# A change to a kernel

A Trainium2 kernel in Tile for eight cores. Each change is traced through the code before it is run; then its result is given, and at the end why.

## The inputs

From the reference program:

~~~python
kernel_name = 'mk_xattn_ffn_d1_seqx_r4_9a0e3e'
~~~

The reference program's inputs, by name, type and shape, before any split over the cores:

~~~text
x: bfloat16 [1, 2048, 256]
ctx_512: bfloat16 [1, 1601, 128]
L0_xattn_Wq: bfloat16 [256, 256]
L0_xattn_Wkv: bfloat16 [512, 128]
L0_xattn_Wo: bfloat16 [256, 256]
L0_ffn_kernel_router_DE: bfloat16 [256, 8]
L0_ffn_kernel_gating_EDF: bfloat16 [8, 256, 512]
L0_ffn_kernel_up_EDF: bfloat16 [8, 256, 512]
L0_ffn_kernel_down_EFD: bfloat16 [8, 512, 256]
~~~

## The kernel

This version passes the check below.

~~~python
import contextlib
import numpy as np
import concourse.bass as bass
from concourse import mybir
from concourse.masks import make_identity
from concourse.kernels.custom_comms.mesh import tile_mesh_allgather_device
F32 = mybir.dt.float32
BF = mybir.dt.bfloat16
ACT = mybir.ActivationFunctionType
ALU = mybir.AluOpType
T = 256
QB = 64
NB = T // QB
S = 1601
NJ = 12
E = 8
FF = 512
def input_shard_spec():
    return {"x": (None, ("core_a", "core_b", "hbm"), None)}
def _consts():
    c = np.zeros((128, 436), np.float32)
    p = np.arange(128)
    c[:, 0] = (p // 16) % 2 == 0
    c[:, 1] = (p // 16) % 2 == 1
    for h in range(8):
        c[:, 2 + h] = p // 16 == h
        c[:, 18 + 8 + h] = p // 16 == h
    for h in range(16):
        c[h, 34 + h % 2] = 1.0
        a = 164 + (h // 2) * 34 + (h % 2) * 17
        c[h, a:a + 17] = 1.0
    c[:, 36:164] = np.eye(128)
    return c
def kernel(tc, ins, outs):
    nc = tc.nc
    x_d = ins["x"][0]
    z_d = ins["ctx_512"][0]
    wq_d, wkv_d, wo_d = ins["L0_xattn_Wq"], ins["L0_xattn_Wkv"], ins["L0_xattn_Wo"]
    wr_d = ins["L0_ffn_kernel_router_DE"]
    wg_d, wu_d, wd_d = (ins["L0_ffn_kernel_gating_EDF"], ins["L0_ffn_kernel_up_EDF"],
                        ins["L0_ffn_kernel_down_EFD"])
    out_d = outs[0][0]
    const_d = nc.inline_tensor(_consts(), name="kconsts")
    with contextlib.ExitStack() as st:
        cp = st.enter_context(tc.sbuf_pool(name="cp", bufs=1))
        wk = st.enter_context(tc.sbuf_pool(name="wk", bufs=2))
        ptp = st.enter_context(tc.sbuf_pool(name="ptp", bufs=12))
        ps_s = st.enter_context(tc.psum_pool(name="ps_s", bufs=2))
        ps_o = st.enter_context(tc.psum_pool(name="ps_o", bufs=1))
        ps_g = st.enter_context(tc.psum_pool(name="ps_g", bufs=2))
        ps_m = st.enter_context(tc.psum_pool(name="ps_m", bufs=1))
        ET = mybir.EngineType
        st.enter_context(tc.manual_schedule(engines={ET.PE, ET.Activation, ET.DVE}))
        cst = cp.tile([128, 436], F32, name="cst")
        x_sb = cp.tile([128, 2, 256], BF, name="x_sb")
        z_sb = cp.tile([128, 13, 128], BF, name="z_sb")
        z64 = cp.tile([128, 128], BF, name="z64")
        wkv_sb = cp.tile([128, 4, 128], BF, name="wkv_sb")
        wq_sb = cp.tile([128, 2, 256], BF, name="wq_sb")
        wo_sb = cp.tile([128, 2, 256], BF, name="wo_sb")
        xr = x_d.rearrange("(t p) d -> p t d", p=128)
        wkvr = wkv_d.rearrange("(o p) l -> p o l", p=128)
        nc.sync.dma_start(out=x_sb[:, 0], in_=xr[:, 0])
        nc.scalar.dma_start(out=wkv_sb[:, 0], in_=wkvr[:, 0])
        nc.sync.dma_start(out=z_sb[:, 0:4, :], in_=z_d[0:512, :].rearrange("(p j) l -> p j l", p=128))
        nc.scalar.dma_start(out=wq_sb[:], in_=wq_d.rearrange("(o p) i -> p o i", p=128))
        nc.sync.dma_start(out=cst[:, 0:36], in_=const_d[:, 0:36])
        nc.sync.dma_start(out=z_sb[:, 4:12, :], in_=z_d[512:1536, :].rearrange("(p j) l -> p j l", p=128))
        nc.sync.dma_start(out=wkv_sb[:, 1:4], in_=wkvr[:, 1:4])
        nc.sync.dma_start(out=x_sb[:, 1], in_=xr[:, 1])
        nc.sync.dma_start(out=z64[0:64, :], in_=z_d[1536:1600, :])
        nc.sync.dma_start(out=z64[64:128, :], in_=z_d[1536:1600, :])
        nc.sync.dma_start(out=z_sb[0:1, 12, :], in_=z_d[1600:1601, :])
        nc.sync.dma_start(out=cst[:, 36:436], in_=const_d[:, 36:436])
        nc.sync.dma_start(out=wo_sb[:], in_=wo_d.rearrange("(o p) i -> p o i", p=128))
        x_res = cp.tile([64, NB, 256], BF, name="x_res")
        nc.sync.dma_start(out=x_res[:], in_=x_d.rearrange("(b p) d -> p b d", p=64))
        wr_b = cp.tile([128, 2, 8], BF, name="wr_b")
        nc.sync.dma_start(out=wr_b[:], in_=wr_d.rearrange("(k p) e -> p k e", p=128))
        wg = cp.tile([128, E, 2, FF], BF, name="wg")
        wu = cp.tile([128, E, 2, FF], BF, name="wu")
        wd = cp.tile([128, E, 4, 256], BF, name="wd")
        for e in range(E):
            nc.sync.dma_start(out=wg[:, e], in_=wg_d[e].rearrange("(k p) f -> p k f", p=128))
            nc.sync.dma_start(out=wu[:, e], in_=wu_d[e].rearrange("(k p) f -> p k f", p=128))
            nc.sync.dma_start(out=wd[:, e], in_=wd_d[e].rearrange("(f p) d -> p f d", p=128))
        zz = cp.tile([128, 512], BF, name="zz")
        nc.vector.memset(zz[:], 0.0)
        def warm(n, w=512):
            dum = ps_g.tile([128, 512], F32, name="dum", tag="g")
            for _ in range(n):
                nc.tensor.matmul(dum[:, 0:w], zz[:, 0:128], zz[:, 0:w])
        warm(5)
        tb = cp.tile([1, 1], F32, name="tb")
        nc.scalar.activation(tb[:], zz[0:1, 0:1], ACT.Exp)
        identb = cp.tile([128, 128], BF, name="identb")
        make_identity(nc, identb[:])
        ident = cst[:, 36:164]
        nhalf = cp.tile([128, 2], F32, name="nhalf")
        nc.gpsimd.memset(nhalf[:], -0.5)
        onesb = cp.tile([64, 128], BF, name="onesb")
        nc.gpsimd.memset(onesb[:], 1.0)
        V = cp.tile([128, NJ, 16, 17], BF, name="V")
        VL = cp.tile([128, 4, 2, 34], BF, name="VL")
        v1r = cp.tile([1, 16, 17], BF, name="v1r")
        def rstd_of(mv, n, w, out):
            ve = wk.tile([128, 2], F32, name="ve")
            nc.vector.tensor_scalar(ve[0:n, 0:w], mv, 1e-5, None, ALU.add)
            nc.gpsimd.tensor_tensor(out, ve[0:n, 0:w], nhalf[0:n, 0:w], ALU.pow)
        vcopy = nc.vector.tensor_copy
        acopy = nc.scalar.copy
        xn = cp.tile([128, 2, 256], BF, name="xn")
        ln = []
        for t in range(2):
            st1 = cp.tile([128, 6], F32, name=f"st1{t}")
            mv1 = cp.tile([128, 2], F32, name=f"mv1{t}")
            rs1 = cp.tile([128, 1], F32, name=f"rs1{t}")
            ln.append((st1, mv1, rs1))
        def ln_a(t):
            st1, mv1, rs1 = ln[t]
            nc.vector.bn_stats(st1[:], x_sb[:, t, :])
            nc.vector.bn_aggr(mv1[:], st1[:])
            rstd_of(mv1[:, 1:2], 128, 1, rs1[:])
        def ln_b(t):
            st1, mv1, rs1 = ln[t]
            nc.vector.tensor_scalar(xn[:, t, :], x_sb[:, t, :], mv1[:, 0:1], rs1[:], ALU.subtract, ALU.mult)
        wkvT = cp.tile([128, 512], BF, name="wkvT")
        wqT = cp.tile([128, 2, 256], BF, name="wqT")
        zT = cp.tile([128, 13 * 128], BF, name="zT")
        zT1 = cp.tile([128, 1], BF, name="zT1")
        KT = [cp.tile([128, 13 * 128], BF, name=f"KT{u}") for u in range(2)]
        K1 = [cp.tile([128, 1], F32, name=f"K1{u}") for u in range(2)]
        xnT = cp.tile([128, 2, 256], BF, name="xnT")
        Qp = [cp.tile([128, 2, T], BF, name=f"Qp{u}") for u in range(2)]
        Qz = [cp.tile([128, 4, 2, T], BF, name=f"Qz{u}") for u in range(2)]
        for u in range(2):
            nc.gpsimd.memset(Qz[u][:], 0.0)
        def ztrans(c, eng):
            pz = ps_g.tile([128, 512], BF, name="pz", tag="g")
            for i in range(4):
                nc.tensor.transpose(pz[:, i * 128:(i + 1) * 128], z_sb[:, 4 * c + i, :], identb[:])
            eng(zT[:, c * 512:(c + 1) * 512], pz[:])
        def kproj(u, c, eng):
            pk = ps_g.tile([128, 512], F32, name="pk", tag="g")
            nc.tensor.matmul(pk[:], wkvT[:, u * 128:(u + 1) * 128], zT[:, c * 512:(c + 1) * 512])
            eng(KT[u][:, c * 512:(c + 1) * 512], pk[:])
        def vproj(j0, eng):
            pv = ps_g.tile([128, 2, 256], F32, name="pv", tag="g")
            for i in range(2):
                nc.tensor.matmul(pv[:, i, :], zT[:, (j0 + i) * 128:(j0 + i + 1) * 128], wkvT[:, 256:512])
            eng(V[:, j0:j0 + 2, :, 0:16], pv[:].rearrange("p i (h d) -> p i h d", d=16))
        def xtrans(t):
            px = ps_g.tile([128, 2, 128], BF, name="px", tag="g")
            for k in range(2):
                nc.tensor.transpose(px[:, k, :], xn[:, t, k * 128:(k + 1) * 128], identb[:])
            vcopy(xnT[:, :, t * 128:(t + 1) * 128], px[:])
        def qproj(u, t, split):
            ts = slice(t * 128, (t + 1) * 128)
            pqq = ps_g.tile([128, 128], F32, name="pqq", tag="g")
            for k in range(2):
                nc.tensor.matmul(pqq[:], wqT[:, k, u * 128:(u + 1) * 128], xnT[:, k, ts],
                                 start=(k == 0), stop=(k == 1))
            nc.vector.tensor_scalar(Qp[u][:, 0, ts], pqq[:], cst[:, 0:1], None, ALU.mult)
            if split:
                nc.scalar.mul(Qp[u][:, 1, ts], pqq[:], cst[:, 1:2])
            else:
                nc.vector.tensor_scalar(Qp[u][:, 1, ts], pqq[:], cst[:, 1:2], None, ALU.mult)
            for g in range(4):
                rs = slice(32 * g, 32 * g + 32)
                nc.gpsimd.tensor_copy(Qz[u][rs, g, :, ts], Qp[u][rs, :, ts])
        ln_a(0)
        pw = ps_g.tile([128, 128], BF, name="pw", tag="g")
        nc.tensor.transpose(pw[:], wkv_sb[:, 0, :], identb[:])
        acopy(wkvT[:, 0:128], pw[:])
        warm(1)
        pz = ps_g.tile([128, 512], BF, name="pz0", tag="g")
        for i in range(4):
            nc.tensor.transpose(pz[:, i * 128:(i + 1) * 128], z_sb[:, i, :], identb[:])
        acopy(zT[:, 0:256], pz[:, 0:256])
        ln_b(0)
        vcopy(zT[:, 256:512], pz[:, 256:512])
        pq = ps_g.tile([128, 2, 256], BF, name="pq", tag="g")
        for k in range(2):
            for o in range(2):
                nc.tensor.transpose(pq[:, k, o * 128:(o + 1) * 128], wq_sb[:, o, k * 128:(k + 1) * 128], identb[:])
        vcopy(wqT[:], pq[:])
        xtrans(0)
        pk = ps_g.tile([128, 512], F32, name="pk0", tag="g")
        for i in range(2):
            nc.tensor.matmul(pk[:, 256 * i:256 * i + 256], wkvT[:, 0:128], zT[:, 256 * i:256 * i + 256])
        acopy(KT[0][:, 0:512], pk[:])
        qproj(0, 0, False)
        nc.gpsimd.memset(V[:, :, :, 16:17], 1.0)
        nc.gpsimd.memset(VL[:], 0.0)
        nc.gpsimd.memset(VL[0:64, :, 0, :].rearrange("p g (a c) -> p g a c", a=2)[:, :, :, 16:17], 1.0)
        nc.gpsimd.memset(VL[64:128, :, 1, :].rearrange("p g (a c) -> p g a c", a=2)[:, :, :, 16:17], 1.0)
        nc.gpsimd.memset(v1r[:], 1.0)
        wr = cp.tile([128, 2, 8], F32, name="wr")
        nc.gpsimd.tensor_copy(wr[:], wr_b[:])
        woT = cp.tile([128, 2, 256], BF, name="woT")
        wops = []
        for o in range(2):
            for par in range(2):
                wop = cp.tile([128, 8, 16], BF, name=f"wop{o}{par}")
                nc.gpsimd.tensor_copy(wop[:], wo_sb[:, o, :].rearrange("p (r a d) -> p r a d", a=2, d=16)[:, :, par, :])
                wops.append(wop)
        V1 = cp.tile([16, 272], BF, name="V1")
        P1 = cp.tile([16, NB, 2, QB], BF, name="P1")
        kbs = [cp.tile([128, 16], BF, name=f"kb{u}") for u in range(2)]
        def wkv_rest():
            pw = ps_g.tile([128, 384], BF, name="pwr", tag="g")
            for o in range(3):
                nc.tensor.transpose(pw[:, o * 128:(o + 1) * 128], wkv_sb[:, o + 1, :], identb[:])
            vcopy(wkvT[:, 128:512], pw[:])
        def left_t():
            pz = ps_g.tile([128, 256], BF, name="pz3", tag="g")
            nc.tensor.transpose(pz[:, 0:128], z64[:], identb[:])
            nc.tensor.transpose(pz[:, 128:129], z_sb[0:1, 12, :], identb[0:1, 0:1])
            vcopy(zT[:, 1536:1664], pz[:, 0:128])
            vcopy(zT1[:], pz[:, 128:129])
        def left_k():
            for u in range(2):
                pk = ps_g.tile([128, 65], F32, name="pk3", tag="g")
                nc.tensor.matmul(pk[:, 0:64], wkvT[:, u * 128:(u + 1) * 128], zT[:, 1536:1600])
                nc.tensor.matmul(pk[:, 64:65], wkvT[:, u * 128:(u + 1) * 128], zT1[:])
                vcopy(KT[u][:, 1536:1600], pk[:, 0:64])
                vcopy(K1[u][:], pk[:, 64:65])
                nc.vector.tensor_scalar(kbs[u][:], cst[:, 2 + 16 * u:18 + 16 * u], K1[u][:], None, ALU.mult)
        def left_v():
            pv = ps_g.tile([128, 256], F32, name="pv3", tag="g")
            nc.tensor.matmul(pv[:], zT[:, 1536:1664], wkvT[:, 256:512])
            for u in range(2):
                sl = slice(64 * u, 64 * u + 64)
                for a in range(2):
                    vcopy(VL[sl, :, u, 17 * a:17 * a + 16],
                          pv[sl, 128 * u:128 * u + 128].rearrange("p (g a d) -> p g a d", a=2, d=16)[:, :, a, :])
        def left_v1():
            pv1 = ps_g.tile([1, 256], F32, name="pv1", tag="g")
            nc.tensor.matmul(pv1[:], zT1[:], wkvT[:, 256:512])
            vcopy(v1r[:, :, 0:16], pv1[:].rearrange("p (h d) -> p h d", d=16))
        def left_v1b():
            pv1b = ps_g.tile([16, 272], F32, name="pv1b", tag="g")
            nc.tensor.matmul(pv1b[:], onesb[0:1, 0:16], v1r[:].rearrange("p h d -> p (h d)"))
            nc.vector.tensor_tensor(V1[:], pv1b[:], cst[0:16, 164:436], ALU.mult)
        def wo_t(o):
            pw2 = ps_g.tile([128, 2, 128], BF, name="pw2", tag="g")
            for par in range(2):
                nc.tensor.transpose(pw2[:, par, :], wops[2 * o + par][:].rearrange("p r d -> p (r d)"), identb[:])
            vcopy(woT[:, :, o * 128:(o + 1) * 128], pw2[:])
        p1 = cp.tile([16, T], F32, name="p1")
        def key1_s():
            ps1 = ps_g.tile([16, 256], F32, name="ps1", tag="g")
            n = 0
            for u in range(2):
                for par in range(2):
                    nc.tensor.matmul(ps1[:], kbs[u][:], Qp[u][:, par, :], start=(n == 0), stop=(n == 3))
                    n += 1
            nc.scalar.activation(p1[:], ps1[:], ACT.Exp, scale=0.25)
            for par in range(2):
                nc.vector.tensor_scalar(P1[:, :, par, :], p1[:].rearrange("p (b q) -> p b q", b=NB),
                                        cst[0:16, 34 + par:35 + par], None, ALU.mult)
        def prologue_rest():
            for f in (lambda: ztrans(1, vcopy), wkv_rest, lambda: kproj(0, 1, vcopy), lambda: ztrans(2, vcopy),
                      lambda: kproj(0, 2, vcopy), lambda: vproj(0, vcopy), lambda: vproj(2, vcopy),
                      lambda: qproj(1, 0, False), lambda: kproj(1, 0, vcopy), lambda: vproj(4, vcopy),
                      lambda: vproj(6, vcopy), lambda: kproj(1, 1, vcopy), lambda: vproj(8, vcopy),
                      lambda: vproj(10, vcopy), left_t, lambda: kproj(1, 2, vcopy), lambda: ln_a(1),
                      left_k, lambda: ln_b(1), left_v, left_v1, lambda: xtrans(1), left_v1b,
                      lambda: qproj(0, 1, False), lambda: qproj(1, 1, False), lambda: wo_t(0), lambda: wo_t(1),
                      key1_s):
                f()
                yield
        def chain(b, o_ps, ctx):
            r = wk.tile([128, 8], F32, name="r")
            on = wk.tile([128, 8, 16], F32, name="on")
            for a in range(2):
                sl = slice(64 * a, 64 * a + 64)
                nc.vector.reciprocal(r[sl, :], o_ps[sl, :, 17 * a + 16])
                nc.vector.tensor_tensor(on[sl, :, :], o_ps[sl, :, 17 * a:17 * a + 16],
                                        r[sl, :].unsqueeze(2).to_broadcast([64, 8, 16]), ALU.mult)
            yield
            pt = ps_m.tile([128, 128], F32, name="pt", tag="m")
            nc.tensor.transpose(pt[:], on[:].rearrange("p r d -> p (r d)"), ident)
            oT = wk.tile([128, 2, 128], BF, name="oT")
            vcopy(oT[:, 0, :], pt[:])
            nc.vector.tensor_tensor(oT[:, 1, :], pt[:], oT[:, 0, :], ALU.subtract)
            yield
            pw3 = ps_m.tile([64, 256], F32, name="pw3", tag="m")
            n = 0
            for hl in range(2):
                for a in range(2):
                    nc.tensor.matmul(pw3[:], oT[:, hl, 64 * a:64 * a + 64], woT[:, a, :], start=(n == 0), stop=(n == 3))
                    n += 1
            x1 = wk.tile([64, 256], F32, name="x1", bufs=4)
            nc.vector.tensor_tensor(x1[:], pw3[:], x_res[:, b, :], ALU.add)
            st2 = wk.tile([64, 6], F32, name="st2")
            mv2 = wk.tile([64, 2], F32, name="mv2")
            rs2 = wk.tile([64, 1], F32, name="rs2")
            nc.vector.bn_stats(st2[:], x1[:])
            nc.vector.bn_aggr(mv2[:], st2[:])
            rstd_of(mv2[:, 1:2], 64, 1, rs2[:])
            yield
            xn2 = wk.tile([64, 256], F32, name="xn2")
            nc.vector.tensor_scalar(xn2[:], x1[:], mv2[:, 0:1], rs2[:], ALU.subtract, ALU.mult)
            yield
            px2 = ps_m.tile([128, 2, 64], F32, name="px2", tag="m")
            for k in range(2):
                nc.tensor.transpose(px2[:, k, :], xn2[:, k * 128:(k + 1) * 128], cst[0:64, 36:100])
            xT = wk.tile([128, 2, 64], F32, name="xT")
            xTb = wk.tile([128, 2, 64], BF, name="xTb", bufs=4)
            vcopy(xT[:], px2[:])
            vcopy(xTb[:], px2[:])
            yield
            pr = ps_m.tile([64, 8], F32, name="pr", tag="m")
            for k in range(2):
                nc.tensor.matmul(pr[:], xT[:, k, :], wr[:, k, :], start=(k == 0), stop=(k == 1))
            lg = wk.tile([64, 8], F32, name="lg")
            vcopy(lg[:], pr[:])
            m8 = wk.tile([64, 8], F32, name="m8")
            nc.vector.max(m8[:], lg[:])
            nm = wk.tile([64, 1], F32, name="nm")
            nc.vector.tensor_scalar(nm[:], m8[:, 0:1], -1.0, None, ALU.mult)
            yield
            pe = wk.tile([64, 8], F32, name="pe")
            sm = wk.tile([64, 1], F32, name="sm")
            nc.scalar.activation(pe[:], lg[:], ACT.Exp, bias=nm[:], accum_out=sm[:])
            yield
            rr = wk.tile([64, 1], F32, name="rr")
            nc.vector.reciprocal(rr[:], sm[:])
            yield
            ep = wk.tile([64, 8], F32, name="ep")
            nc.scalar.activation(ep[:], pe[:], ACT.Exp, scale=rr[:])
            yield
            me = wk.tile([64, 8], F32, name="me")
            s2 = wk.tile([64, 1], F32, name="s2")
            nc.vector.scalar_tensor_tensor(me[:], lg[:], m8[:, 1:2], ep[:], ALU.is_ge, ALU.mult, accum_out=s2[:])
            r2 = wk.tile([64, 1], F32, name="r2")
            nc.vector.reciprocal(r2[:], s2[:])
            w = wk.tile([64, 8], BF, name="w")
            nc.vector.tensor_scalar(w[:], me[:], r2[:], 0.5, ALU.mult, ALU.mult)
            wdg = wk.tile([64, 8, 64], BF, name="wdg")
            nc.vector.tensor_tensor(wdg[:], identb[0:64, 0:64].unsqueeze(1).to_broadcast([64, 8, 64]),
                                    w[:].unsqueeze(2).to_broadcast([64, 8, 64]), ALU.mult)
            yield
            pwb = ps_m.tile([128, 8, 64], F32, name="pwb", tag="m")
            nc.tensor.matmul(pwb[:].rearrange("p e t -> p (e t)"), onesb[:], wdg[:].rearrange("p e t -> p (e t)"))
            xw = wk.tile([128, 2, 8, 64], BF, name="xw", bufs=4)
            for k in range(2):
                nc.vector.tensor_tensor(xw[:, k], pwb[:], xTb[:, k, :].unsqueeze(1).to_broadcast([128, 8, 64]), ALU.mult)
            ctx.update(x1=x1, xTb=xTb, xw=xw)
            yield
        every = cp.tile([64, NB, 8, 256], BF, name="every")
        class Experts:
            def __init__(self, b, ctx):
                self.b, self.x1, self.xTb, self.xw = b, ctx["x1"], ctx["xTb"], ctx["xw"]
                self.pd = None
                self.next = 0
                self.q_tanh, self.q_prod, self.q_down = [], [], []
            def gate_up(self, half, pool=None):
                if half == 0:
                    if pool is None:
                        self.pg = ps_g.tile([128, 2, 4, 64], F32, name="pg", tag="g")
                    else:
                        self.pg = pool.tile([128, 2, 4, 2, 64], F32, name="pg", tag="s")[:, 0].rearrange(
                            "p (a f) c q -> p a (f c) q", a=2)
                e, pg = self.next, self.pg
                for f in range(4):
                    for k in range(2):
                        if half == 0:
                            nc.tensor.matmul(pg[:, 0, f, :], wg[:, e, k, f * 128:(f + 1) * 128], self.xTb[:, k, :],
                                             start=(k == 0), stop=(k == 1))
                        else:
                            nc.tensor.matmul(pg[:, 1, f, :], wu[:, e, k, f * 128:(f + 1) * 128], self.xw[:, k, e, :],
                                             start=(k == 0), stop=(k == 1))
                if half == 1:
                    self.next += 1
                    self.q_tanh.append((e, pg))
            def tanh(self, it):
                e, pg = it
                th = wk.tile([128, 4, 64], F32, name="th", bufs=3)
                nc.scalar.activation(th[:], pg[:, 0], ACT.Tanh, scale=0.5)
                self.q_prod.append((e, pg, th))
            def prod(self, it):
                e, pg, th = it
                a = wk.tile([128, 4, 64], F32, name="a")
                nc.vector.scalar_tensor_tensor(a[:], th[:], 1.0, pg[:, 0], ALU.add, ALU.mult)
                h = wk.tile([128, 4, 64], BF, name="h", bufs=4)
                nc.vector.tensor_tensor(h[:], a[:], pg[:, 1], ALU.mult)
                self.q_down.append((e, h))
            def down(self, it):
                e, h = it
                if self.pd is None:
                    self.fresh = self.b + 2 not in d_tiles
                    if self.fresh:
                        od = ps_o.tile([128, 400], F32, name="od", tag="o")
                        self.pd = od[:, 272:400].rearrange("p (r c) -> p r c", c=64)
                    else:
                        self.pd = d_tiles[self.b + 2]
                for dd in range(2):
                    for f in range(4):
                        nc.tensor.matmul(self.pd[:, dd, :], wd[:, e, f, dd * 128:(dd + 1) * 128], h[:, f, :],
                                         start=(self.fresh and e == 0 and f == 0 and dd == 0),
                                         stop=(e == E - 1 and f == 3), skip_group_check=True)
                if e == E - 1:
                    fins.append(self.finish())
                    next(fins[-1])
            def idle(self):
                return self.next == E and not (self.q_tanh or self.q_prod or self.q_down)
            def finish(self):
                b = self.b
                ds = wk.tile([128, 2, 64], F32, name="ds")
                vcopy(ds[:], self.pd)
                yield
                pf = ps_m.tile([64, 256], F32, name="pf", tag="m")
                for dd in range(2):
                    nc.tensor.transpose(pf[:, dd * 128:(dd + 1) * 128], ds[:, dd, :], ident)
                Y = wk.tile([64, 256], BF, name="Y")
                nc.vector.tensor_tensor(Y[:], pf[:], self.x1[:], ALU.add)
                tile_mesh_allgather_device(tc, every[:, b], Y[:], "R p f -> S p R f",
                                           replica_groups=[list(range(8))])
                nc.sync.dma_start(out=out_d.rearrange("(r b p) d -> b p r d", r=8, p=64)[b], in_=every[:, b])
                yield
        slots = [(b, s) for b in range(NB) for s in range(25)]
        banks = [(k, g) for k in range(25) for g in range(4)]
        tiles = [banks[i:i + 2] for i in range(0, 100, 2)]
        o_tiles = {}
        d_tiles = {}
        left = {b: 100 for b in range(NB)}
        started = set()
        def scores(tl, full=False):
            ps = ps_s.tile([128, 2, 4, 2, 64], F32, name="ps", tag="s")
            for i in range(4):
                for bi, (k, g) in enumerate(tl):
                    b, s = slots[4 * k + i]
                    rows = slice(32 * g, 32 * g + 32)
                    if full and s < 24:
                        u, j = divmod(s, 12)
                        nc.tensor.matmul(ps[:, bi, i], KT[u][:, j * 128:(j + 1) * 128],
                                         Qz[u][:, g, :, b * QB:(b + 1) * QB])
                    elif full:
                        for u in range(2):
                            nc.tensor.matmul(ps[64 * u:64 * u + 64, bi, i], KT[u][:, 1536:1600],
                                             Qz[u][:, g, :, b * QB:(b + 1) * QB], tile_position=(0, 64 * u))
                    elif s < 24:
                        u, j = divmod(s, 12)
                        nc.tensor.matmul(ps[:, bi, i], KT[u][rows, j * 128:(j + 1) * 128],
                                         Qp[u][rows, :, b * QB:(b + 1) * QB], tile_position=(32 * g, 0))
                    else:
                        for u in range(2):
                            nc.tensor.matmul(ps[64 * u:64 * u + 64, bi, i], KT[u][rows, 1536:1600],
                                             Qp[u][rows, :, b * QB:(b + 1) * QB], tile_position=(32 * g, 64 * u))
            return ps
        def expo(ps):
            pt = ptp.tile([128, 2, 4, 128], BF, name="ptile")
            nc.scalar.activation(pt[:].rearrange("p a b c -> p (a b c)"), ps[:].rearrange("p a b c d -> p (a b c d)"),
                                 ACT.Exp, scale=0.25)
            return pt
        pend = []
        cur_b = [0]
        def av(b, s, g, pslot):
            if b not in o_tiles:
                od = ps_o.tile([128, 400], F32, name="od", tag="o")
                o_tiles[b] = od[:, 0:272].rearrange("p (r c) -> p r c", c=34)
                d_tiles[b] = od[:, 272:400].rearrange("p (r c) -> p r c", c=64)
            o = o_tiles[b]
            first = b not in started
            started.add(b)
            if s < 24:
                u, j = divmod(s, 12)
                pr = 4 * u + g
                nc.tensor.matmul(o[:, pr, :], pslot,
                                 V[:, j, 2 * pr:2 * pr + 2, :].rearrange("p a c -> p (a c)"),
                                 start=first, stop=False, skip_group_check=True)
            else:
                nc.tensor.matmul(o.rearrange("p (u g) c -> p u g c", u=2)[:, :, g, :], pslot,
                                 VL[:, g, :, :], start=False, stop=False, skip_group_check=True)
            left[b] -= 1
            if left[b] == 0:
                nc.tensor.matmul(o.rearrange("p r c -> p (r c)"),
                                 P1[:, b].rearrange("p a q -> p (a q)"),
                                 V1[:], start=False, stop=True, skip_group_check=True)
        def av_push(tl, pt):
            for bi, (k, g) in enumerate(tl):
                for i in range(4):
                    b, s = slots[4 * k + i]
                    pend.append((b, s, g, pt[:, bi, i, :]))
        def av_run():
            b = cur_b[0]
            rest = []
            for it in pend:
                if it[0] == b:
                    av(*it)
                else:
                    rest.append(it)
            pend[:] = rest
            if left[b] == 0:
                block_done(b)
                cur_b[0] = min(b + 1, NB - 1)
        jobs = prologue_rest()
        chains, ffns, fins = [], [], []
        def step(q):
            while q:
                try:
                    next(q[0])
                    return
                except StopIteration:
                    q.pop(0)
        def block_done(b):
            ctx = {}
            def go():
                yield from chain(b, o_tiles[b], ctx)
                ffns.append(Experts(b, ctx))
            c = go()
            next(c)
            chains.append(c)
        def chain_step():
            if chains:
                try:
                    next(chains[0])
                except StopIteration:
                    chains.pop(0)
        n_t = len(tiles)
        pts = []
        credit = 0.0
        na = 0
        for ti in range(n_t + 2):
            x = ffns[0] if ffns and ffns[0].b + 2 in d_tiles else None
            busy = x is not None and x.next < E
            if ti < n_t:
                ps = scores(tiles[ti], full=(ti >= 2 and not busy))
            next(jobs, None)
            n_prod = n_down = 0
            if x is not None:
                n_prod, n_down = len(x.q_prod), len(x.q_down)
                while x.q_tanh:
                    x.tanh(x.q_tanh.pop(0))
            if ti < n_t:
                pts.append((tiles[ti], expo(ps)))
            chain_step()
            step(fins)
            new = False
            if x is not None:
                for _ in range(n_prod):
                    x.prod(x.q_prod.pop(0))
                for _ in range(n_down):
                    x.down(x.q_down.pop(0))
                credit += 0.9
                if x.next < E and credit >= 1.0:
                    new = True
                    credit -= 1.0
                    x.gate_up(0)
            lag = 5 if ti < 12 else max(2, 5 - (ti - 10) // 2)
            while na <= ti - lag:
                av_push(*pts[na])
                na += 1
            cb = cur_b[0]
            if cb < 3 or cb in d_tiles or not any(f.b == cb - 3 for f in ffns):
                av_run()
            if ti == n_t + 1:
                av_run()
            next(jobs, None)
            if new:
                x.gate_up(1)
            if x is not None and x.idle():
                ffns.pop(0)
                credit = 0.0
        while chains or ffns or fins:
            x = ffns[0] if ffns else None
            chain_step()
            step(fins)
            if x is not None:
                n_prod, n_down = len(x.q_prod), len(x.q_down)
                while x.q_tanh:
                    x.tanh(x.q_tanh.pop(0))
                for _ in range(n_prod):
                    x.prod(x.q_prod.pop(0))
                if x.next < E:
                    pool = ps_s if x.next % 2 else None
                    x.gate_up(0, pool)
                    chain_step()
                    x.gate_up(1, pool)
                for _ in range(n_down):
                    x.down(x.q_down.pop(0))
                if x.idle():
                    ffns.pop(0)
~~~

## The check

Each version is built for the chip and then run in the instruction-level simulator with its race detector on. The run must end, and the outputs must be finite and agree with the reference within bounds. A version can fail by a data race, a semaphore race, a deadlock, NaN or inf, wrong values, a read of memory that it has not written, or a refusal by the build. The simulator fills memory that was never written with NaN and refuses most reads of bytes that still belong to an earlier tile. Tile gives a tile its slot at its first write; tiles of one tag take their slots in the order in which the code first writes them, while other ready work may be reordered; a deadlock over slots is found when the kernel is built.

## Change 1, to the kernel above

~~~diff
--- before.py
+++ after.py
@@ -100,6 +100,8 @@
         nc.gpsimd.memset(nhalf[:], -0.5)
         onesb = cp.tile([64, 128], BF, name="onesb")
         nc.gpsimd.memset(onesb[:], 1.0)
+        ebase = cp.tile([64, 8], F32, name="ebase")
+        nc.gpsimd.memset(ebase[:], float(np.e))
         V = cp.tile([128, NJ, 16, 17], BF, name="V")
         VL = cp.tile([128, 4, 2, 34], BF, name="VL")
         v1r = cp.tile([1, 16, 17], BF, name="v1r")
@@ -133,8 +135,7 @@
         xnT = cp.tile([128, 2, 256], BF, name="xnT")
         Qp = [cp.tile([128, 2, T], BF, name=f"Qp{u}") for u in range(2)]
         Qz = [cp.tile([128, 4, 2, T], BF, name=f"Qz{u}") for u in range(2)]
-        for u in range(2):
-            nc.gpsimd.memset(Qz[u][:], 0.0)
+        nc.vector.memset(Qz[0][:], 0.0)
         def ztrans(c, eng):
             pz = ps_g.tile([128, 512], BF, name="pz", tag="g")
             for i in range(4):
@@ -190,6 +191,7 @@
             nc.tensor.matmul(pk[:, 256 * i:256 * i + 256], wkvT[:, 0:128], zT[:, 256 * i:256 * i + 256])
         acopy(KT[0][:, 0:512], pk[:])
         qproj(0, 0, False)
+        nc.gpsimd.memset(Qz[1][:], 0.0)
         nc.gpsimd.memset(V[:, :, :, 16:17], 1.0)
         nc.gpsimd.memset(VL[:], 0.0)
         nc.gpsimd.memset(VL[0:64, :, 0, :].rearrange("p g (a c) -> p g a c", a=2)[:, :, :, 16:17], 1.0)
@@ -303,6 +305,7 @@
             xn2 = wk.tile([64, 256], F32, name="xn2")
             nc.vector.tensor_scalar(xn2[:], x1[:], mv2[:, 0:1], rs2[:], ALU.subtract, ALU.mult)
             yield
+            yield
             px2 = ps_m.tile([128, 2, 64], F32, name="px2", tag="m")
             for k in range(2):
                 nc.tensor.transpose(px2[:, k, :], xn2[:, k * 128:(k + 1) * 128], cst[0:64, 36:100])
@@ -318,35 +321,47 @@
             vcopy(lg[:], pr[:])
             m8 = wk.tile([64, 8], F32, name="m8")
             nc.vector.max(m8[:], lg[:])
-            nm = wk.tile([64, 1], F32, name="nm")
-            nc.vector.tensor_scalar(nm[:], m8[:, 0:1], -1.0, None, ALU.mult)
-            yield
+            dl = wk.tile([64, 8], F32, name="dl")
+            nc.vector.tensor_scalar(dl[:], lg[:], m8[:, 0:1], None, ALU.subtract)
             pe = wk.tile([64, 8], F32, name="pe")
+            nc.gpsimd.tensor_tensor(pe[:], ebase[:], dl[:], ALU.pow)
+            yield
+            yield
             sm = wk.tile([64, 1], F32, name="sm")
-            nc.scalar.activation(pe[:], lg[:], ACT.Exp, bias=nm[:], accum_out=sm[:])
-            yield
+            nc.vector.tensor_reduce(sm[:], pe[:], mybir.AxisListType.X, ALU.add)
+            p8 = wk.tile([64, 8], F32, name="p8")
+            nc.vector.max(p8[:], pe[:])
             rr = wk.tile([64, 1], F32, name="rr")
             nc.vector.reciprocal(rr[:], sm[:])
-            yield
-            ep = wk.tile([64, 8], F32, name="ep")
-            nc.scalar.activation(ep[:], pe[:], ACT.Exp, scale=rr[:])
-            yield
-            me = wk.tile([64, 8], F32, name="me")
-            s2 = wk.tile([64, 1], F32, name="s2")
-            nc.vector.scalar_tensor_tensor(me[:], lg[:], m8[:, 1:2], ep[:], ALU.is_ge, ALU.mult, accum_out=s2[:])
-            r2 = wk.tile([64, 1], F32, name="r2")
-            nc.vector.reciprocal(r2[:], s2[:])
+            dp = wk.tile([64, 1], F32, name="dp")
+            nc.vector.scalar_tensor_tensor(dp[:], p8[:, 1:2], p8[:, 0:1], rr[:], ALU.subtract, ALU.mult)
+            t2 = wk.tile([64, 1], F32, name="t2")
+            nc.gpsimd.tensor_tensor(t2[:], ebase[:, 0:1], dp[:], ALU.pow)
+            yield
+            wv = wk.tile([64, 4], F32, name="wv")
+            nc.vector.tensor_scalar(wv[:, 0:1], t2[:], 1.0, 2.0, ALU.add, ALU.mult)
+            nc.vector.reciprocal(wv[:, 1:2], wv[:, 0:1])
+            nc.vector.tensor_tensor(wv[:, 2:3], wv[:, 1:2], t2[:], ALU.mult)
+            nc.vector.tensor_tensor(wv[:, 3:4], wv[:, 1:2], wv[:, 2:3], ALU.subtract)
+            yield
+            wa = wk.tile([64, 8], F32, name="wa")
+            nc.vector.tensor_scalar(wa[:], lg[:], m8[:, 0:1], wv[:, 3:4], ALU.is_ge, ALU.mult)
+            wb = wk.tile([64, 8], F32, name="wb")
+            nc.vector.tensor_scalar(wb[:], lg[:], m8[:, 1:2], wv[:, 2:3], ALU.is_ge, ALU.mult)
             w = wk.tile([64, 8], BF, name="w")
-            nc.vector.tensor_scalar(w[:], me[:], r2[:], 0.5, ALU.mult, ALU.mult)
+            nc.vector.tensor_tensor(w[:], wa[:], wb[:], ALU.add)
             wdg = wk.tile([64, 8, 64], BF, name="wdg")
-            nc.vector.tensor_tensor(wdg[:], identb[0:64, 0:64].unsqueeze(1).to_broadcast([64, 8, 64]),
+            nc.gpsimd.tensor_tensor(wdg[:], identb[0:64, 0:64].unsqueeze(1).to_broadcast([64, 8, 64]),
                                     w[:].unsqueeze(2).to_broadcast([64, 8, 64]), ALU.mult)
+            yield
             yield
             pwb = ps_m.tile([128, 8, 64], F32, name="pwb", tag="m")
             nc.tensor.matmul(pwb[:].rearrange("p e t -> p (e t)"), onesb[:], wdg[:].rearrange("p e t -> p (e t)"))
             xw = wk.tile([128, 2, 8, 64], BF, name="xw", bufs=4)
             for k in range(2):
                 nc.vector.tensor_tensor(xw[:, k], pwb[:], xTb[:, k, :].unsqueeze(1).to_broadcast([128, 8, 64]), ALU.mult)
+                if k == 0:
+                    yield
             ctx.update(x1=x1, xTb=xTb, xw=xw)
             yield
         every = cp.tile([64, NB, 8, 256], BF, name="every")
@@ -411,7 +426,7 @@
                 ds = wk.tile([128, 2, 64], F32, name="ds")
                 vcopy(ds[:], self.pd)
                 yield
-                pf = ps_m.tile([64, 256], F32, name="pf", tag="m")
+                pf = ps_g.tile([64, 256], F32, name="pf", tag="g")
                 for dd in range(2):
                     nc.tensor.transpose(pf[:, dd * 128:(dd + 1) * 128], ds[:, dd, :], ident)
                 Y = wk.tile([64, 256], BF, name="Y")
@@ -527,7 +542,7 @@
             x = ffns[0] if ffns and ffns[0].b + 2 in d_tiles else None
             busy = x is not None and x.next < E
             if ti < n_t:
-                ps = scores(tiles[ti], full=(ti >= 2 and not busy))
+                ps = scores(tiles[ti], full=(ti >= 2))
             next(jobs, None)
             n_prod = n_down = 0
             if x is not None:
@@ -536,12 +551,13 @@
                     x.tanh(x.q_tanh.pop(0))
             if ti < n_t:
                 pts.append((tiles[ti], expo(ps)))
-            chain_step()
-            step(fins)
             new = False
             if x is not None:
                 for _ in range(n_prod):
                     x.prod(x.q_prod.pop(0))
+            chain_step()
+            step(fins)
+            if x is not None:
                 for _ in range(n_down):
                     x.down(x.q_down.pop(0))
                 credit += 0.9
@@ -566,20 +582,25 @@
                 credit = 0.0
         while chains or ffns or fins:
             x = ffns[0] if ffns else None
+            if x is None:
+                chain_step()
+                step(fins)
+                continue
+            n_prod, n_down = len(x.q_prod), len(x.q_down)
+            while x.q_tanh:
+                x.tanh(x.q_tanh.pop(0))
+            for _ in range(n_prod):
+                x.prod(x.q_prod.pop(0))
+            new = x.next < E
+            pool = ps_s if x.next % 2 else None
+            if new:
+                x.gate_up(0, pool)
             chain_step()
             step(fins)
-            if x is not None:
-                n_prod, n_down = len(x.q_prod), len(x.q_down)
-                while x.q_tanh:
-                    x.tanh(x.q_tanh.pop(0))
-                for _ in range(n_prod):
-                    x.prod(x.q_prod.pop(0))
-                if x.next < E:
-                    pool = ps_s if x.next % 2 else None
-                    x.gate_up(0, pool)
-                    chain_step()
-                    x.gate_up(1, pool)
-                for _ in range(n_down):
-                    x.down(x.q_down.pop(0))
-                if x.idle():
-                    ffns.pop(0)
+            if new:
+                x.gate_up(1, pool)
+            for _ in range(n_down):
+                x.down(x.q_down.pop(0))
+            chain_step()
+            if x.idle():
+                ffns.pop(0)
~~~

### Trace

1. The hunks in order.
- `ebase` [64,8] F32 in `cp`, filled with e on GpSimd.
- `Qz[0]` zeroed on VectorE; `Qz[1]` zeroed on GpSimd after `qproj(0, 0, False)`.
- One more yield in `chain` after `xn2`.
- Router: new tiles `dl`, `p8`, `dp`, `t2`, `wv`, `wa`, `wb`. `pe` and `t2` come from GpSimd pow, and `wdg` is built on GpSimd.
- More yields, one of them between the two reads of `pwb`, which is tag "m" with one slot.
- `pf` moves from `ps_m` to `ps_g` tag "g", two slots.
- `full` becomes `ti >= 2`.
- `prod` moves ahead of `chain_step`/`step(fins)`; the tail loop is reordered.

2. Is `Qz` zeroed before it is filled? `nc.vector.memset(Qz[0][:], 0.0)` stands before the first `qproj`, whose four GpSimd copies write `Qz[0]` slices; Tile orders this write-after-write across engines. `Qz[1]` is first copied into by `qproj(1, 0, False)`, job index 7. Jobs run two per trip, so that is trip 3, and the new memset is traced before the trips begin. The first score with u=1 has s=12, so k=3 and tile 6. Both halves are zeroed and filled before reading.

3. Does always-full scoring change a value? A full score contracts all 128 rows of `KT[u]` against `Qz[u][:, g]`, nonzero only in rows 32g..32g+31. That is the same sum as the row-tiled form. The t=1 columns come from jobs 23 and 24 (trips 11 and 12); block 2 starts at slot 50, k=12, tile 24. The s=24 branch writes column halves at `64 * u`, matching the output's start partition. The sums agree.

4. Router arithmetic. With `dl = lg - m8[0]`, `pe = e^dl`: the base is positive and the exponent at most 0, so it stays finite and the largest entry is 1. `sm` ≥ 1, so `rr` is finite. `dp = (p8[1] - p8[0]) * rr`, the difference of the two softmax values, and `t2 = e^dp`. `wv0 = 2(1+t2)`, `wv1 = 0.5/(1+t2)`, `wv2 = wv1*t2`, `wv3 = wv1 - wv2`. The top expert gets wv3+wv2 = wv1 and the second gets wv2.
The old form is e^p1/(e^p1+e^p2) times 0.5, and likewise for p2. The two forms are identical. The mask still uses `lg` and `m8`, so the selection does not move.

5. Operand legality. The GpSimd operands `ebase`, `dl`, `dp`, `identb`, `w` are all in SBUF, all starting at partition 0; the Trainium skill bars GpSimd from PSUM. `max` gets 8 elements. `scalar_tensor_tensor` keeps the argument order of the removed call. `tensor_reduce(sm, pe, AxisListType.X, ALU.add)` reduces the free dimension into fp32; its positional order cannot be checked from the printed lines. A small doubt stays there.

6. `pwb` is held over a yield. Could another tag "m" tile be first written between its two readers? Only `chains[0]` advances past its first yield. A chain begun in `block_done` runs only to `on`, without PSUM. `pf` was the other user of "m" and has left it. The single slot is safe.

7. `pf` in "g": can it ask for a slot whose release is traced later on an engine that it blocks? In the main loop, expert e gets gate_up in trip i, tanh in i+1, prod in i+2. When `step(fins)` runs, at most one `pg` lacks its prod, because `prod` now precedes it. One slot is therefore free or has its release already traced.
In the tail, `gate_up(0)` comes before `step(fins)`, so two live `pg` in "g" plus `pf` would block. That needs a pending `pf` while the running block already has an expert awaiting prod. The dates settle whether that occurs.

8. Dates. Block 0 ends with tile 13; at ti=16 the lag is 2, so tiles 13 and 14 are pushed and `block_done(0)` runs. The new chain has 14 yields, so next number 15 ends it: ti=30, where it was 27. Block 1 is done at ti=27 and block 2's `od` is opened at 28. `Experts(0)` is active from 31; credit reaches 1.8 at 32, so gate_up runs from 32 to 39. The last prod is at 41 and the last down at 42, where the `ds` copy is traced too. `pf` comes at 43, when no `pg` is live.

9. Does the longer chain let block 3's `od` displace block 2's while downs still use `d_tiles[2]`? Block 2 is done at ti=39. At 40, 41 and 42 `any(f.b == cb - 3 for f in ffns)` is true, so `av_run` is skipped; the pop comes at the end of 42. At 43 block 3 opens `od`, with the readers of the old one (the chain up to `on` at 39, `ds` at 42) already traced. The guard needs `Experts(0)` present from 40, and it is appended at 30. Exponential tiles held meanwhile are 36 to 43, eight of twelve slots. No cycle there.

10. Chain 1 resumes at 31 and ends at 44. `Experts(1)` is active from 45 with `d_tiles[3]` present, gating e0 to e5 in 46..51. Chain 2 makes its second step at 45, releasing `on`. At ti=51 `av_run` runs twice with `left[3] == 0`, so block 3 gets two chains. That repeats the same results, and the fifth `on` needs block 2's `on` released, which happened at 45.

11. Tail. Trip 1: prod e4, tanh e5, gate_up e6 in "g"; e5 and e6 fill both slots, but `fins` is empty, block 0's finish having ended at 44. Trip 2 gates e7 in `ps_s`. Trip 5: down e7, `ds`, pop. Chain 2 takes two steps a trip and appends `Experts(2)` in trip 4. Trip 6: `gate_up(0)` of its e0 takes one "g" slot, then `pf` takes the other, whose last `pg` was read by prod long before. The same holds at later block changes, since `idle()` requires empty queues. The suspicion of step 7 has no trip in which it occurs.

12. Remaining slots. `x1`, `xTb`, `xw` have four slots and five uses; the fifth waits on block 0's, whose last readers date from trip 43 or earlier. Fresh `od` tiles for blocks 2 and 3 open only after the previous expert's `ds`. With x None, the tail still steps both lists.

13. Forecast. No fault found. The riskiest new access is `pf` in "g" after `gate_up(0)` in the tail; it is closed by `idle()` together with the immediate pop, which leave only e0 live. What remains in doubt is the argument order of `tensor_reduce` and the accuracy of GpSimd pow. The version is expected to pass.

Verdict before the run: it passes the check (chance of passing: 84 in 100).

### Result

The version passed the check.

## Why change 1 passed

A near version deadlocked:

~~~text
concourse.bass_interp.DeadlockException: Deadlock detected!
Tile pf_2543 (needed by I-2544, InstMatmult from kernel.py::431) is waiting for a slot of tag 'm' of pool 'ps_m' (bufs=1); all of that tag's slots are held by pwb_2539.
If the tiles on a line above must be live at the same time, raise bufs= for their tag or give some of them another tag.
Core 0, ins I-2545, InstMatmult from kernel.py::431 deadlocked waiting for instruction I-2544, InstMatmult from kernel.py::431 to start in instruction I-2545
Core 0, ins I-2547, InstTensorTensor from kernel.py::433 deadlocked waiting for instruction I-2545, InstMatmult from kernel.py::431 to complete in instruction I-2547
[cut]
~~~

From that version to this one:

~~~diff
--- before.py
+++ after.py
@@ -427,5 +427,5 @@
                 vcopy(ds[:], self.pd)
                 yield
-                pf = ps_m.tile([64, 256], F32, name="pf", tag="m")
+                pf = ps_g.tile([64, 256], F32, name="pf", tag="g")
                 for dd in range(2):
                     nc.tensor.transpose(pf[:, dd * 128:(dd + 1) * 128], ds[:, dd, :], ident)
~~~

The easiest place to break is tag "m", whose pool has `bufs=1`. The chain now stops after `if k == 0:` between its two reads of `pwb`, and the tail calls `chain_step()`, `step(fins)`, then `chain_step()` in one trip. Whatever `finish` traces there falls between those reads.

By count this happens in tail trip 17. Block 3's chain is started twice by the two `av_run()` calls at `ti == n_t + 1`. The second chain's 13th step writes `pwb` and does the k=0 read. `step(fins)` then traces block 2's `pf`, and the second `chain_step()` traces the k=1 read.

In the near version `pf` was in "m". The message says it waits for a slot "held by pwb_2539". The add into `Y` waits for `pf` and stands before the k=1 read on VectorE, whose order the kernel fixes by `manual_schedule`, so `pwb` is never released. The message names the tiles; that it is this trip is likely, from counting.

`pf = ps_g.tile(..., tag="g")` removes the meeting. "g" has two slots: in trip 17 `gate_up(0)` of the next block's e0 holds one, and the other's last `pg` had its `prod` in trip 14. The rule is the message's: tiles live together need more slots or another tag.

On a chip. No chip run of this version is shown, and a pass in the simulator leaves that open.

The trace in hindsight. The forecast was right. Step 6 decided it by asking whether anything can claim "m" between the two `pwb` reads; steps 7 and 11 close the slots of "g". The trace did not locate the trip in which the old tag would have met `pwb`; by count it is tail trip 17.

Step 6 has two false phrases. "`pf` was the other user of "m"": `pt`, `pw3`, `px2` and `pr` also use it, within the same chain. "without PSUM": the part of the chain up to `on` reads `o_ps`, which is PSUM; it takes no "m" tile.

The pass settles step 5's doubt about the `tensor_reduce` argument order and, within the check's bounds, step 13's doubt about pow.

To carry over. When a yield is put between two reads of a tile whose tag has one slot, list what the other generators trace at that yield and check that none of it takes the same tag.
